# Rebalancing the attention front half: moving work from the vector engine to GpSimd and reordering the score, softmax and residual-statistics steps across the engines

A Trainium2 kernel in raw Bass, reviewed for correctness before it was run.

## The reference

~~~python
import numpy as np
import jax
import jax.numpy as jnp
def _softmax(x, axis=-1):
    return jax.nn.softmax(x, axis=axis)
def _gelu(x):
    return jax.nn.gelu(x, approximate=True)
def _silu(x):
    return jax.nn.silu(x)
def _sigmoid(x):
    return jax.nn.sigmoid(x)
def _layernorm(x, axis=-1, eps=1e-05):
    m = jnp.mean(x, axis=axis, keepdims=True)
    v = jnp.var(x, axis=axis, keepdims=True)
    return (x - m) / jnp.sqrt(v + eps)
def _scatter_add(tgt, idx, src, axis=0):
    return tgt.at[idx].add(src)
def _segment_sum(src, seg, n):
    return jax.ops.segment_sum(src, seg, n)
kernel_name = 'mk_lm_tower_d1_tok_ids512_r4_9d927a'
def setup_inputs(seed: int=0):
    np.random.seed(seed)
    _w = jnp.asarray
    def _rec_inputs():
        import jax
        import jax.numpy as jnp
        _rk = jax.random.key(seed)
        x = jax.random.randint(jax.random.fold_in(_rk, 1), (2, 2048), 0, 64, jnp.int32)
        return x
    x = _rec_inputs()
    def _L0_tok_setup():
        import jax, jax.numpy as jnp
        import numpy as np
        key = jax.random.key(seed)
        k1, k2 = jax.random.split(key)
        N_SYMBOLS, D = (64, 128)
        B, T = (64, 256)
        val = np.sqrt(3.0) * np.sqrt(2.0 / (N_SYMBOLS + D))
        weight = jax.random.uniform(k1, (N_SYMBOLS, D), jnp.float32, -val, val)
        x = jax.random.randint(k2, (B, T), 0, N_SYMBOLS, dtype=jnp.int64)
        end_ids = jnp.arange(2, dtype=jnp.int64)
        return {'weight': weight, 'x': x, 'end_ids': end_ids}
    _L0_tok_all = _L0_tok_setup()
    _L0_tok_in = {k: v for k, v in _L0_tok_all.items() if k in ('weight', 'end_ids')}
    del _L0_tok_all
    def _L0_attn_setup():
        import jax, jax.numpy as jnp
        import numpy as np
        EPS = 1e-05
        def _layernorm(x):
            mu = x.mean(axis=-1, keepdims=True)
            var = x.var(axis=-1, keepdims=True)
            return (x - mu) / jnp.sqrt(var + EPS)
        key = jax.random.key(seed)
        k1, k2, k3, k4, k5 = jax.random.split(key, 5)
        B, T, E, H = (8, 512, 128, 8)
        d = E // H
        return {'input1': jax.random.normal(k1, (B, T, E), dtype=jnp.float32), 'Wq': jax.random.normal(k2, (H, d), dtype=jnp.float32) * 0.1, 'Wk': jax.random.normal(k3, (H, d), dtype=jnp.float32) * 0.1, 'Wv': jax.random.normal(k4, (H, d, d), dtype=jnp.float32) * 0.1, 'Wm': jax.random.normal(k5, (E, E), dtype=jnp.float32) * 0.05}
    _L0_attn_all = _L0_attn_setup()
    _L0_attn_in = {k: v for k, v in _L0_attn_all.items() if k in ('Wq', 'Wk', 'Wv', 'Wm')}
    del _L0_attn_all
    def _L0_ffn_setup():
        import jax, jax.numpy as jnp
        import numpy as np
        D = 128
        E = 8
        K = 2
        EXP = 4
        LN_EPS = 1e-05
        key = jax.random.key(seed)
        ks = jax.random.split(key, 8)
        B, T = (8, 512)
        Dh = D * EXP
        x = jax.random.normal(ks[0], (B, T, D), dtype=jnp.float32)
        ln_g = jnp.ones((D,), dtype=jnp.float32)
        ln_b = jnp.zeros((D,), dtype=jnp.float32)
        lim_r = np.sqrt(6.0 / (D + E)).astype(np.float32)
        w_r = jax.random.uniform(ks[1], (E, D), dtype=jnp.float32, minval=-lim_r, maxval=lim_r)
        b_r = jnp.zeros((E,), dtype=jnp.float32)
        lim1 = np.sqrt(6.0 / (D + Dh)).astype(np.float32)
        W1 = jax.random.uniform(ks[2], (E, D, Dh), dtype=jnp.float32, minval=-lim1, maxval=lim1)
        b1 = jnp.zeros((E, Dh), dtype=jnp.float32)
        W2 = jax.random.uniform(ks[3], (E, Dh, D), dtype=jnp.float32, minval=-lim1, maxval=lim1)
        b2 = jnp.zeros((E, D), dtype=jnp.float32)
        return {'x': x, 'ln_g': ln_g, 'ln_b': ln_b, 'w_r': w_r, 'b_r': b_r, 'W1': W1, 'b1': b1, 'W2': W2, 'b2': b2}
    _L0_ffn_all = _L0_ffn_setup()
    _L0_ffn_in = {k: v for k, v in _L0_ffn_all.items() if k in ('ln_g', 'ln_b', 'w_r', 'b_r', 'W1', 'b1', 'W2', 'b2')}
    del _L0_ffn_all
    return {'x': x, 'L0_tok_weight': _L0_tok_in['weight'], 'L0_tok_end_ids': _L0_tok_in['end_ids'], 'L0_attn_Wq': _L0_attn_in['Wq'], 'L0_attn_Wk': _L0_attn_in['Wk'], 'L0_attn_Wv': _L0_attn_in['Wv'], 'L0_attn_Wm': _L0_attn_in['Wm'], 'L0_ffn_ln_g': _L0_ffn_in['ln_g'], 'L0_ffn_ln_b': _L0_ffn_in['ln_b'], 'L0_ffn_w_r': _L0_ffn_in['w_r'], 'L0_ffn_b_r': _L0_ffn_in['b_r'], 'L0_ffn_W1': _L0_ffn_in['W1'], 'L0_ffn_b1': _L0_ffn_in['b1'], 'L0_ffn_W2': _L0_ffn_in['W2'], 'L0_ffn_b2': _L0_ffn_in['b2']}
def reference(x, L0_tok_weight, L0_tok_end_ids, L0_attn_Wq, L0_attn_Wk, L0_attn_Wv, L0_attn_Wm, L0_ffn_ln_g, L0_ffn_ln_b, L0_ffn_w_r, L0_ffn_b_r, L0_ffn_W1, L0_ffn_b1, L0_ffn_W2, L0_ffn_b2):
    import jax
    import jax.numpy as jnp
    def _L0_tok_ref(weight, x, end_ids):
        import jax, jax.numpy as jnp
        import numpy as np
        emb = weight[x]
        end_vecs = weight[end_ids] * jnp.asarray(1.5, weight.dtype)
        B, T, D = emb.shape
        def step(carry, inp):
            vec, has = carry
            e_t, x_t = inp
            eq = x_t[:, None] == end_ids[None, :]
            is_end = eq.any(axis=1)
            idx = jnp.argmax(eq, axis=1)
            out = e_t + jnp.where((has & ~is_end)[:, None], vec, jnp.zeros((), e_t.dtype))
            new_vec = jnp.where(is_end[:, None], end_vecs[idx], vec)
            new_has = has | is_end
            return ((new_vec, new_has), out)
        init = (jnp.zeros((B, D), emb.dtype), jnp.zeros((B,), dtype=bool))
        _, outs = jax.lax.scan(step, init, (emb.transpose(1, 0, 2), x.T), reverse=True)
        return outs.transpose(1, 0, 2)
    def _L0_attn_ref(input1, Wq, Wk, Wv, Wm):
        import jax, jax.numpy as jnp
        import numpy as np
        EPS = 1e-05
        def _layernorm(x):
            mu = x.mean(axis=-1, keepdims=True)
            var = x.var(axis=-1, keepdims=True)
            return (x - mu) / jnp.sqrt(var + EPS)
        B, T, E = input1.shape
        H, d = Wq.shape
        xn = _layernorm(input1)
        xh = xn.reshape(B, T, H, d)
        Q = jnp.einsum('bthd,hd->bht', xh, Wq)
        K = jnp.einsum('bthd,hd->bht', xh, Wk)
        V = jnp.einsum('bthd,hde->bhte', xh, Wv)
        A = -(Q[:, :, :, None] - K[:, :, None, :]) ** 2
        P = jax.nn.softmax(A / d ** 0.5, axis=-1)
        O = jnp.einsum('bhts,bhse->bhte', P, V)
        head_result = O.transpose(0, 2, 1, 3).reshape(B, T, E)
        return head_result @ Wm + input1
    def _L0_ffn_ref(x, ln_g, ln_b, w_r, b_r, W1, b1, W2, b2):
        import jax, jax.numpy as jnp
        import numpy as np
        D = 128
        E = 8
        K = 2
        EXP = 4
        LN_EPS = 1e-05
        B, T, d = x.shape
        mu = jnp.mean(x, axis=-1, keepdims=True)
        var = jnp.mean(jnp.square(x - mu), axis=-1, keepdims=True)
        h = (x - mu) * jax.lax.rsqrt(var + LN_EPS) * ln_g + ln_b
        logits = jnp.einsum('btd,ed->bte', h, w_r) + b_r
        topk_vals, topk_idx = jax.lax.top_k(logits, K)
        gates = jax.nn.softmax(topk_vals, axis=-1)
        hf = h.reshape(B * T, d)
        hid = jax.nn.gelu(jnp.einsum('nd,edf->nef', hf, W1) + b1, approximate=False)
        expert_stack = jnp.einsum('nef,efd->ned', hid, W2) + b2
        idx_flat = topk_idx.reshape(B * T, K)
        gates_flat = gates.reshape(B * T, K)
        gathered = jnp.take_along_axis(expert_stack, idx_flat[:, :, None], axis=1)
        mixed = jnp.sum(gathered * gates_flat[:, :, None], axis=1).reshape(B, T, d)
        return x + mixed
    h = _L0_tok_ref(L0_tok_weight, x, L0_tok_end_ids)
    h = h + _L0_attn_ref(_layernorm(h, axis=-1), L0_attn_Wq, L0_attn_Wk, L0_attn_Wv, L0_attn_Wm)
    h = h + _L0_ffn_ref(_layernorm(h, axis=-1), L0_ffn_ln_g, L0_ffn_ln_b, L0_ffn_w_r, L0_ffn_b_r, L0_ffn_W1, L0_ffn_b1, L0_ffn_W2, L0_ffn_b2)
    return h
_drawn_inputs = setup_inputs
def setup_inputs(seed=0):
    import zlib
    import numpy as np
    out = dict(_drawn_inputs(seed))
    spreads = {'L0_ffn_ln_g': (1.0, 0.2),
     'L0_ffn_ln_b': (0.0, 0.1),
     'L0_ffn_b_r': (0.0, 0.359),
     'L0_ffn_b1': (0.0, 0.294),
     'L0_ffn_b2': (0.0, 0.1)}
    factors = {'L0_attn_Wq': 5.748, 'L0_attn_Wk': 6.091}
    for name, (base, spread) in spreads.items():
        noise = np.random.default_rng([zlib.crc32(name.encode()), seed]).standard_normal(out[name].shape)
        drawn = base * np.exp(spread * noise) if base else spread * noise
        out[name] = jnp.asarray(drawn.astype(out[name].dtype))
    for name, factor in factors.items():
        out[name] = (out[name] * factor).astype(out[name].dtype)
    return out
~~~

## The kernel before

This version passed the check below.

Parts that the change does not touch are left out, as marked.

~~~python
from contextlib import ExitStack
import numpy as np
import concourse.bass as bass
from concourse import mybir
F32 = mybir.dt.float32
F32R = mybir.dt.float32r
BF16 = mybir.dt.bfloat16
I32 = mybir.dt.int32
ALU = mybir.AluOpType
ACT = mybir.ActivationFunctionType
AX = mybir.AxisListType
P = 128
B, T, D = 2, 2048, 128
SYM = 64
STATES = 3
CLS = STATES * SYM
ROWS = B * CLS
NT = ROWS // P
H, HD = 8, 16
HA = HD + 1
VB = 2 * HA
LOW = 32
KR = LOW + B * H
Q_HI, Q_LO = 2 * LOW, 3 * LOW
E, DH = 8, 512
FT = DH // P
J = T // P
EPS = 1e-5
HALF = 64
PAIRS = H // 2
ABSENT = 1e18
BANK = 512
UNITS = NT * PAIRS
HT = 2 * B
def build(nc, x, weight, end_ids, columns, wv, wm, b_r, w1, ffn_columns, b2, w2, out):
    ctx = ExitStack()
    with ctx:
        def sb(name, shape, dt=F32):
            return ctx.enter_context(nc.sbuf_tensor(name, shape, dt))
        def sem(name):
            return ctx.enter_context(nc.semaphore(name))
        ps = ctx.enter_context(nc.psum_tensor("ps", [P, 8, BANK], F32))
# ... lines 43 to 93 left out
        cls_dram = nc.dram_tensor("cls_dram", [1, B * J * P], BF16).ap()
# ... lines 95 to 250 left out
        BK_QUERY, BK_KEY, BK_CLS = 4, 3, 2
        DIRECT_BANKS = (0, 1)
        TURNED_BANKS = (2, 4, 5)
        NEAR_BANKS = (3, 2, 1)
        O_BANKS = (7, 6)
        CHAIN_BANKS = (3, 0, 3)
        ROUTE_BANKS = (4, 5, 4)
        FIRST_BANKS = (1, 2, 6)
        FIRST_DOWN = (7, 5, 4)
        TILE_COLS = (slice(0, P), slice(P, 2 * P), slice(HALF, HALF + P))
        HOT_RUN = J // 2
        HOT_STEPS = HT * J // HOT_RUN
        Y_GROUPS = B * J // 2
        OUTPUTS = [(0, 1), (1, 1)] + [(g, 2) for g in range(2, Y_GROUPS - 2, 2)] + [(Y_GROUPS - 2, 1), (Y_GROUPS - 1, 1)]
        SMALL = 3
# ... lines 266 to 273 left out
        EARLY = E // 2
# ... lines 275 to 286 left out
        def _(sp):
            sp.dma_start(x_i[:], x.rearrange("b (p j) -> p b j", p=P)).then_inc(x_in, 16)
            sp.dma_start(emb[:], weight).then_inc(emb_in, 16)
            sp.dma_start(wv_rows[:], wv).then_inc(wv_in, 16)
            for i in range(4):
                sp.dma_start(w1_f[:, 2 * i:2 * i + 2, :],
# ... lines 293 to 309 left out
        def _(pool):
# ... lines 311 to 315 left out
            def settle():
                pool.wait_ge(pool_step, n)
            G = nc.gpsimd
            step(G.memset(ident[:], 0.0))
            G.memset(kq_cols[:], 0.0).then_inc(kq_zero, 1)
            G.memset(query_side[:].bitcast(F32), 0.0).then_inc(query_zero, 1)
            step(G.memset(head_mask[:], 1.0))
            settle()
            G.affine_select(out=ident[:], in_=ident[:], compare_op=ALU.not_equal, fill=1.0,
# ... lines 325 to 327 left out
            G.iota(iota_row[:], pattern=[[1, SYM]], base=0, channel_multiplier=0,
                   allow_small_or_imprecise_dtypes=True).then_inc(iota_ready, 1)
            step(G.affine_select(out=head_mask[:], in_=head_mask[:], compare_op=ALU.is_ge, fill=0.0,
                                 base=0, pattern=[[-HD, H]], channel_multiplier=1))
            settle()
            G.affine_select(out=head_mask[:], in_=head_mask[:], compare_op=ALU.is_ge, fill=0.0,
                            base=HD - 1, pattern=[[HD, H]], channel_multiplier=-1).then_inc(mask_ready, 1)
            G.iota(iota_code[:], pattern=[[1, STATES]], base=0, channel_multiplier=0,
                   allow_small_or_imprecise_dtypes=True).then_inc(iota_ready, 1)
            step(G.memset(neg_half[:], -0.5))
            step(G.memset(batch_sel[:, 0], 1.0))
            step(G.memset(batch_sel[:, 1], 0.0))
# ... lines 340 to 347 left out
            step(G.affine_select(out=batch_sel[:, 0:3, 1], in_=batch_sel[:, 0:3, 1], compare_op=ALU.is_ge, fill=0.0,
                                 base=-STATES, pattern=[[0, 3], [0, H]], channel_multiplier=1))
            step(G.affine_select(out=own_batch[:, 0:1], in_=own_batch[:, 0:1], compare_op=ALU.is_ge, fill=0.0,
                                 base=STATES - 1, pattern=[[0, 1]], channel_multiplier=-1))
            step(G.affine_select(out=own_batch[:, 1:2], in_=own_batch[:, 1:2], compare_op=ALU.is_ge, fill=0.0,
                                 base=-STATES, pattern=[[0, 1]], channel_multiplier=1))
            for b in range(B):
                step(G.affine_select(out=state_absent[:], in_=state_absent[:], compare_op=ALU.not_equal,
                                     fill=ABSENT, base=-STATES * b, pattern=[[-1, STATES]],
                                     channel_multiplier=1))
                settle()
            G.affine_select(out=before[:], in_=before[:], compare_op=ALU.is_gt, fill=0.0, base=0,
                            pattern=[[1, E], [-1, E]], channel_multiplier=0).then_inc(select_ready, 1)
            step(G.memset(keys_hl[:].bitcast(F32), 0.0))
            settle()
            G.memset(keys_hl[Q_HI:Q_HI + H].bitcast(F32), -1.0).then_inc(key_zero, 1)
            G.memset(keys_hl[Q_LO:Q_LO + H].bitcast(F32), -1.0).then_inc(key_zero, 1)
            pool.wait_ge(key_zero, 2)
            pool.wait_ge(var_ready, 1)
            G.tensor_tensor(rstd[:, 1, 0:2], var[:, 1, 0:2], neg_half[:, 0:2], ALU.pow).then_inc(rstd_ready, 1)
            def low_w1(e):
                pool.wait_ge(w1_hi_ready, e)
                G.tensor_tensor(w1_lo[:, e], w1_f[:, e], w1_hi[:, e].bitcast(F32), ALU.subtract).then_inc(w1_lo_ready, 1)
            def root(i, k):
                pool.wait_ge(var3_ready, 2 * i + 2 - k)
                G.tensor_tensor(rstd3[:, i, k:k + 1], var3[:, i, k:k + 1], neg_half[:, 0:1],
                                ALU.pow).then_inc(rstd3_ready, 1)
            pool.wait_ge(var_ready, 2)
            G.tensor_tensor(rstd[:, 0], var[:, 0], neg_half[:], ALU.pow).then_inc(rstd_ready, 1)
            def weigh_counts():
                pool.wait_ge(values_copied, 2)
                pool.wait_ge(row_masks, 2)
                step(G.tensor_tensor(count_half[:], count[:].unsqueeze(2)
                                     .to_broadcast([P, B * STATES, 2]), half_of_row[:].unsqueeze(1)
                                     .to_broadcast([P, B * STATES, 2]), ALU.mult))
                settle()
                pool.wait_ge(value_zero, 1)
                for b in range(B):
                    G.tensor_copy(v_cnt[:, :, :, b * VB:(b + 1) * VB].rearrange("p s k (m e) -> p s k m e", m=2)[..., HD],
                                  count_half[:, b * STATES:(b + 1) * STATES].unsqueeze(2)
                                  .to_broadcast([P, STATES, PAIRS, 2])).then_inc(v_ready, 1)
            def weigh_values(b):
                heads_of = [P, PAIRS, 2, HD]
                for st in range(STATES):
                    G.tensor_tensor(v_cnt[:, st, :, b * VB:(b + 1) * VB].rearrange("p k (m e) -> p k m e", m=2)[..., 0:HD],
                                    v_rows[:, st * D:(st + 1) * D].rearrange("p (k m e) -> p k m e", k=PAIRS, m=2),
                                    count_half[:, b * STATES + st].unsqueeze(1).unsqueeze(3).to_broadcast(heads_of),
                                    ALU.mult).then_inc(v_ready, 1)
            weigh_counts()
            weigh_values(0)
            weigh_values(1)
            pool.wait_ge(base_coef, 1)
            for i in range(NT):
                G.tensor_scalar(u_h0[:, i], h0[:, i], base_scale[:, i:i + 1], base_shift[:, i:i + 1], ALU.mult,
                                ALU.add).then_inc(u_ready, 1)
            pool.wait_ge(side_ready, PAIRS - 1)
            pool.wait_ge(last_side, 2)
            for e in range(1, E):
                low_w1(e)
            for i in range(NT):
                root(i, 1)
                root(i, 0)
        @block.scalar
        def _(act):
            act.dma_start(ends_i[:], end_ids.to_broadcast([P, 2])).then_inc(end_in, 16)
            act.dma_start(cols[:], columns).then_inc(cols_in, 16)
            for dst, src in ((wm_sb[:], wm), (br_row[:], b_r.to_broadcast([P, E])), (ffn_cols[:], ffn_columns)):
                act.dma_start(dst, src).then_inc(small_in, 16)
            act.wait_ge(ident_ready, 2)
            nc.scalar.activation(warm[:], iota_part[:], ACT.Exp, scale=-1.0)
            act.wait_ge(query_zero, 1)
            act.wait_ge(row_masks, 1)
            nc.scalar.activation(query_side[0:KR].rearrange("p (b q) -> p b q", b=B),
                                 batch_of_row[0:KR].unsqueeze(2).to_broadcast([KR, B, CLS]), ACT.Copy).then_inc(batch_rows, 1)
            nc.scalar.activation(v_cnt[:, :, :, B * VB:P].rearrange("p s k n -> p (s k) n"),
                                 ident[:, 0:P - B * VB].unsqueeze(1).to_broadcast([P, STATES * PAIRS, P - B * VB]),
                                 ACT.Copy, scale=0.0).then_inc(value_zero, 1)
            for n, (a, z) in enumerate(((0, 2), (2, 3))):
                act.wait_ge(h0_done, n + 1)
                nc.scalar.activation(h0[:, a:z], ps[:, BK_H0, a * D:z * D].rearrange("p (t d) -> p t d", d=D),
                                     ACT.Copy).then_inc(h0_ready, 1)
            def high_w1(e):
                act.wait_ge(w1_in[e // 2], 16)
                nc.scalar.activation(w1_hi[:, e], w1_f[:, e], ACT.Copy).then_inc(w1_hi_ready, 1)
            def squares(n):
                k, st = n // STATES, n % STATES
                act.wait_ge(turned_done, n + 1)
                nc.scalar.activation(prob[:, k, st], turned_bank(n), ACT.Square, scale=0.5).then_inc(square_ready, 1)
            def spread_near(i):
                act.wait_ge(closest_ready, PAIRS * (i + 1))
                nc.scalar.activation(near[:, i], closest[:, i].unsqueeze(2).to_broadcast([P, H, SYM]), ACT.Square,
                                     scale=0.5).then_inc(near_ready, 1)
            def exps(i, k):
                act.wait_ge(shift_ready, i * PAIRS + k + 1)
                p = prob[:, k, :, tile(i)]
                nc.scalar.activation(p, p, ACT.Exp, scale=-1.0).then_inc(prob_ready, 1)
            def turn_heads(i):
                act.wait_ge(headst_done, i + 1)
                nc.scalar.activation(heads_t[:, i], ps[:, att_bank(i), 2 * P:3 * P], ACT.Copy).then_inc(headst_ready, 1)
# ... lines 447 to 463 left out
            high_w1(6)
            act.wait_ge(clsrow_done, 1)
            nc.scalar.activation(cls_row[:], ps[0:B * J, BK_CLS, 0:P], ACT.Copy).then_inc(clsrow_ready, 1)
            high_w1(7)
            def spread_keys(h):
                act.wait_ge(key_split, 2)
                nc.scalar.activation(key_side[:, :, h], keys_hl[:].bitcast(F32), ACT.Copy,
                                     scale=head_of_row[:, h:h + 1]).then_inc(last_side, 1)
            spread_keys(H - 2)
            spread_keys(H - 1)
            act.wait_ge(count_done, 1)
            nc.scalar.activation(count[:], ps[:, BK_CNT, 256:256 + B * STATES], ACT.Copy).then_inc(values_copied, 1)
            act.wait_ge(v_done, 1)
            nc.scalar.activation(v_rows[:], ps[:, BK_QV, 0:STATES * D], ACT.Copy).then_inc(values_copied, 1)
            act.wait_ge(cols_in, 16)
            for n in range(5):
                squares(n)
            spread_near(0)
            for n in range(5, 11):
                squares(n)
            exps(0, 0)
            squares(11)
            exps(0, 1)
            spread_near(1)
            exps(0, 2)
            exps(0, 3)
            exps(1, 0)
            exps(1, 1)
            spread_near(2)
            exps(1, 2)
            exps(1, 3)
            turn_heads(0)
            for k in range(PAIRS):
                exps(2, k)
            take_residual(0)
            nc.scalar.activation(warm2[:], iota_part[:], ACT.Gelu)
            act.wait_ge(small_in, 16 * SMALL)
            def first_gelu(i, f):
                act.wait_ge(first_done, i + 1)
                nc.scalar.activation(hid[:, 0, f, tile(i)], ps[:, FIRST_BANKS[i], f * P:(f + 1) * P], ACT.Gelu,
                                     bias=b1_col[:, 0, f:f + 1]).then_inc(first_ready, 1)
            turn_heads(1)
            take_rows(0)
            take_residual(1)
            turn_heads(2)
            first_gelu(0, 0)
            first_gelu(0, 1)
            first_gelu(0, 2)
            first_gelu(0, 3)
            take_residual(2)
            take_rows(1)
            take_rows(2)
            for f in range(FT):
                first_gelu(1, f)
            for f in range(FT):
                first_gelu(2, f)
            for e in range(1, E):
                for f in range(FT):
                    n = (e - 1) * FT + f
                    if n == FT:
                        act.wait_ge(gap_ready, 1)
                        nc.scalar.activation(pair_tanh[:], pair_gap[:], ACT.Tanh).then_inc(tanh_ready, 1)
                    act.wait_ge(up_done, n + 1)
# ... lines 527 to 536 left out
        def _(dve):
# ... lines 538 to 544 left out
            V = nc.vector
# ... lines 546 to 548 left out
            V.tensor_reduce(batch_of_row[:], ident[:].rearrange("p (j b h) -> p b j h", b=B, h=H), AX.XY,
                            ALU.add).then_inc(row_masks, 1)
            step(V.tensor_reduce(head_of_row[:], ident[:].rearrange("p (j h) -> p h j", h=H), AX.X, ALU.add))
            V.tensor_reduce(half_of_row[:], ident[:].rearrange("p (m c) -> p m c", m=2), AX.X, ALU.add).then_inc(row_masks, 1)
            dve.wait_ge(end_in, 16)
            step(V.tensor_copy(ends_f[:], ends_i[:]))
# ... lines 555 to 562 left out
            settle()
            step(V.tensor_scalar(no_end[:], code[:], 0.0, None, ALU.is_equal))
            settle()
            for b in range(B):
                V.tensor_tensor_scan(local[:, b, ::-1], no_end[:, b, ::-1], code[:, b, ::-1], 0.0,
                                     ALU.mult, ALU.add).then_inc(total_ready, 1)
            for s, k in ((1, 1), (2, 0)):
                step(V.tensor_scalar(end_hot[:, s:s + 1], iota_part[0:SYM], ends_f[0:SYM, k:k + 1], 1.5,
# ... lines 571 to 573 left out
            V.tensor_tensor(gather[:], ident[0:SYM, 0:SYM].unsqueeze(1).to_broadcast(blocks),
                            end_hot[:].unsqueeze(2).to_broadcast(blocks), ALU.add).then_inc(gather_ready, 1)
            def hot_symbols(q):
                c = slice(q * J // 4, (q + 1) * J // 4)
# ... lines 578 to 582 left out
            settle()
            step(V.tensor_scalar(total_none[:], total_row[:], 0.0, None, ALU.is_equal))
            settle()
            V.tensor_tensor_scan(carry_row[:, 0:P][:, ::-1], total_none[:, ::-1], total_row[:, ::-1], 0.0,
                                 ALU.mult, ALU.add).then_inc(carry_ready, 1)
            dve.wait_ge(iota_ready, 2)
            hot_symbols(0)
# ... lines 590 to 592 left out
            for b in range(B):
                step(V.tensor_tensor_scan(final[:, b, ::-1], no_end[:, b, ::-1], code[:, b, ::-1],
                                          carry[:, b:b + 1], ALU.mult, ALU.add))
            settle()
            step(V.tensor_tensor(state[:], final[:], no_end[:], ALU.mult))
            settle()
            codes = [P, J, B, STATES]
            V.tensor_tensor(hot_code[:], state[:].rearrange("p b j -> p j b").unsqueeze(3).to_broadcast(codes),
                            iota_code[:].unsqueeze(1).unsqueeze(1).to_broadcast(codes), ALU.is_equal).then_inc(code_ready, 1)
            dve.wait_ge(h0_ready, 1)
            for i in range(2):
                V.bn_stats(stats[:, i], h0[:, i]).then_inc(moments_done, 1)
            dve.wait_ge(moments_done, 2)
            for i in range(2):
                step(V.bn_aggr(mv[:, i], stats[:, i]))
            settle()
            V.tensor_scalar(var[:, 1, 0:2], mv[:, 0:2, 1], 1.0 + EPS, EPS * EPS, ALU.mult, ALU.add).then_inc(var_ready, 1)
            hot_symbols(1)
            dve.wait_ge(cols_in, 16)
            dve.wait_ge(mask_ready, 1)
            dve.wait_ge(kq_zero, 1)
            V.tensor_scalar(kq_cols[:, 0:2, 0:B * H].rearrange("p g (b h) -> p g b h", b=B),
                            head_mask[:].unsqueeze(1).unsqueeze(1).to_broadcast([P, 2, B, H]), wk_col, None,
                            ALU.mult).then_inc(kq_ready, 1)
            V.tensor_scalar(kq_cols[:, 2:4, 0:H], head_mask[:].unsqueeze(1).to_broadcast([P, 2, H]), wq_col, None,
                            ALU.mult).then_inc(kq_ready, 1)
            hot_symbols(2)
            dve.wait_ge(rstd_ready, 1)
            for i in range(2):
                V.tensor_scalar(xn[:, i], h0[:, i], mv[:, i, 0:1], rstd[:, 1, i:i + 1], ALU.subtract,
                                ALU.mult).then_inc(xn_ready, 1)
            hot_symbols(3)
            dve.wait_ge(wv_in, 16)
            V.tensor_tensor(wv_diag[:].rearrange("p (h e) -> p h e", h=H), wv_rows[:].unsqueeze(1).to_broadcast([P, H, HD]),
                            head_mask[:].unsqueeze(2).to_broadcast([P, H, HD]), ALU.mult).then_inc(diag_ready, 1)
            dve.wait_ge(xnt_done, 1)
            V.tensor_copy(xn_t[:], ps[:, BK_XNT, 0:2 * P]).then_inc(xnt_ready, 1)
            V.scalar_tensor_tensor(out=cls[:], in0=state[:], scalar=float(SYM), in1=x_f[:], op0=ALU.mult,
                                   op1=ALU.add).then_inc(cls_ready, 1)
            dve.wait_ge(h0_ready, 2)
            step(V.bn_stats(stats[:, 2], h0[:, 2]))
            settle()
            step(V.bn_aggr(mv[:, 2], stats[:, 2]))
            settle()
            V.tensor_scalar(var[:, 0], mv[:, :, 1], EPS, None, ALU.add).then_inc(var_ready, 1)
            dve.wait_ge(select_ready, 1)
            dve.wait_ge(countrow_done, 1)
            counts = [B * STATES, 2, SYM]
            V.tensor_scalar(count_row[:], ps[0:B * STATES, BK_CNT, 128:128 + SYM].unsqueeze(1).to_broadcast(counts),
                            own_batch[:, 0:1], None, ALU.mult).then_inc(countrow_ready, 1)
            dve.wait_ge(countrow_ready, 1)
            V.scalar_tensor_tensor(out=count_row[:], in0=ps[0:B * STATES, BK_CNT, 128 + SYM:128 + 2 * SYM].unsqueeze(1)
                                   .to_broadcast(counts), scalar=own_batch[:, 1:2], in1=count_row[:], op0=ALU.mult,
                                   op1=ALU.add).then_inc(countrow_ready, 1)
            dve.wait_ge(countrow_ready, 2)
            step(V.tensor_scalar(is_absent[:], count_row[:, 0], 0.0, None, ALU.is_equal))
            settle()
            pens = [B * STATES, STATES, SYM]
            V.tensor_tensor(penalty[:], is_absent[:].unsqueeze(1).to_broadcast(pens),
                            state_absent[:].unsqueeze(2).to_broadcast(pens), ALU.mult).then_inc(penalty_ready, 1)
            dve.wait_ge(query_split, 1)
            V.tensor_tensor(query_side[Q_LO:Q_LO + H].rearrange("p (b q) -> p b q", b=B),
                            ps[Q_LO:Q_LO + H, BK_QUERY, 0:CLS].unsqueeze(1).to_broadcast([H, B, CLS]),
                            query_side[Q_LO:Q_LO + H].bitcast(F32).rearrange("p (b q) -> p b q", b=B),
                            ALU.subtract).then_inc(query_split, 1)
            def residual_coefficients():
                dve.wait_ge(rstd_ready, 2)
                step(V.tensor_scalar(base_scale[:], rstd[:, 0], 1.0, None, ALU.add))
                V.scalar_tensor_tensor(out=base_shift[:], in0=mv[:, :, 0], scalar=-1.0, in1=rstd[:, 0], op0=ALU.mult,
                                       op1=ALU.mult).then_inc(base_coef, 1)
            dve.wait_ge(keyrow_done, 1)
# ... lines 664 to 670 left out
            def spread_keys(k):
                pair = [P, STATES, 2, SYM]
                V.tensor_tensor(key_side[:, :, 2 * k:2 * k + 2], keys_hl[:].bitcast(F32).unsqueeze(2).to_broadcast(pair),
                                head_of_row[:, 2 * k:2 * k + 2].unsqueeze(1).unsqueeze(3).to_broadcast(pair),
                                ALU.mult).then_inc(side_ready, 1)
            def closest_keys(i, k):
                n = i * PAIRS + k
                dve.wait_ge(direct_done, n + 1)
                V.tensor_reduce(closest[:, i, 2 * k:2 * k + 2],
                                direct_bank(n).rearrange("p (s m c) -> p m s c", s=STATES, m=2), AX.XY, ALU.min,
                                apply_absolute_value=True).then_inc(closest_ready, 1)
            def shift(i, k):
                dve.wait_ge(square_ready, STATES * (k + 1))
                dve.wait_ge(neart_done, i + 1)
# ... lines 685 to 687 left out
            def class_ids():
                for t, a, z, own, first in ((0, 0, P, 1, 0), (1, 0, HALF, 1, P), (1, HALF, P, 0, -1), (2, 0, HALF, 0, -1),
                                            (2, HALF, P, 1, -HALF), (3, 0, P, 1, HALF)):
                    step(V.tensor_scalar(hot_id[a:z, t:t + 1], iota_part[a:z], float(own), float(first), ALU.mult,
                                         ALU.add))
            def normalise_heads(i):
                dve.wait_ge(o_done, PAIRS * (i + 1))
                o = (ps[:, O_BANKS[i % 2]].rearrange("p (k n) -> p k n", k=PAIRS)[:, :, 0:B * VB]
                     .rearrange("p k (b m e) -> p b k m e", b=B, m=2))
                rows = ((0, P, i // 2),) if i != 1 else ((0, HALF, 0), (HALF, P, 1))
                for a, z, b in rows:
                    step(V.reciprocal(rden[a:z, i], o[a:z, b, :, :, HD]))
                settle()
                for a, z, b in rows:
                    V.tensor_tensor(heads[a:z, i], o[a:z, b, :, :, 0:HD], rden[a:z, i].unsqueeze(3)
                                    .to_broadcast([z - a, PAIRS, 2, HD]), ALU.mult).then_inc(heads_ready, 1)
            def residual(i):
                dve.wait_ge(att_done, i + 1)
                V.bn_stats(stats3[:, i], ps[:, att_bank(i), 3 * P:4 * P]).then_inc(mean_read, 1)
                dve.wait_ge(mean_read, i + 1)
                step(V.bn_aggr(mv3[:, i], stats3[:, i]))
                settle()
                V.tensor_scalar(var3[:, i, 1:2], mv3[:, i, 1:2], 1.0 + EPS, EPS * EPS, ALU.mult, ALU.add).then_inc(var3_ready, 1)
                V.tensor_scalar(var3[:, i, 0:1], mv3[:, i, 1:2], EPS, None, ALU.add).then_inc(var3_ready, 1)
            def double_norm(i):
                dve.wait_ge(rstd3_ready, 2 * i + 1)
                dve.wait_ge(h1_ready, i + 1)
                V.tensor_scalar(hn[:, i], h1[:, i], mv3[:, i, 0:1], rstd3[:, i, 1:2], ALU.subtract, ALU.mult).then_inc(hn_ready, 1)
            def split_rows(i):
                c = slice(i * P, (i + 1) * P)
                dve.wait_ge(hnt_ready, i + 1)
                V.tensor_copy(hn_hi[:, c], hn_t[:, c]).then_inc(hn_split, 1)
                dve.wait_ge(hn_split, 2 * i + 1)
                V.tensor_tensor(hn_lo[:, c], hn_t[:, c], hn_hi[:, c].bitcast(F32), ALU.subtract).then_inc(hn_split, 1)
            def read_logits(i):
                dve.wait_ge(logit_done, i + 1)
                V.tensor_tensor(logit[:, i], ps[:, ROUTE_BANKS[i], P:P + E], br_row[:], ALU.add).then_inc(logit_read, 1)
            def base_rows(i):
                dve.wait_ge(rstd3_ready, 2 * i + 2)
                step(V.tensor_scalar(acc[:, i], h1[:, i], mv3[:, i, 0:1], rstd3[:, i, 0:1], ALU.subtract, ALU.mult))
                settle()
                V.tensor_tensor(acc[:, i], h1[:, i], acc[:, i], ALU.add).then_inc(acc_step, 1)
            spread_keys(0)
            spread_keys(1)
            residual_coefficients()
            spread_keys(2)
            for u in range(2 * PAIRS):
                closest_keys(u // PAIRS, u % PAIRS)
            for k in range(3):
                shift(0, k)
            closest_keys(2, 0)
            closest_keys(2, 1)
            shift(0, 3)
            closest_keys(2, 2)
            shift(1, 0)
            shift(1, 1)
            closest_keys(2, 3)
            shift(1, 2)
            normalise_heads(0)
            shift(1, 3)
            for k in range(PAIRS):
                shift(2, k)
            dve.wait_ge(small_in, 16 * SMALL)
            residual(0)
            normalise_heads(1)
            double_norm(0)
            base_rows(0)
            normalise_heads(2)
            residual(1)
            split_rows(0)
            double_norm(1)
            residual(2)
            read_logits(0)
            split_rows(1)
            double_norm(2)
            base_rows(1)
# ... lines 764 to 774 left out
            settle()
            step(V.tensor_tensor(above[:], above[:], tie, ALU.add))
            settle()
            step(V.tensor_reduce(rank[:], above[:], AX.X, ALU.add))
            settle()
            step(V.scalar_tensor_tensor(out=pair_logit[:], in0=rank[:], scalar=2.0, in1=logit[:], op0=ALU.is_lt,
                                        op1=ALU.mult))
            step(V.tensor_scalar(pair_half[:], rank[:], 2.0, 0.5, ALU.is_lt, ALU.mult))
            settle()
            step(V.tensor_reduce(pair_sum[:, :, 0], pair_logit[:], AX.X, ALU.add))
            settle()
            V.scalar_tensor_tensor(out=pair_gap[:], in0=pair_sum[:].to_broadcast([P, NT, E]), scalar=-0.5, in1=logit[:],
                                   op0=ALU.mult, op1=ALU.add).then_inc(gap_ready, 1)
            base_rows(2)
            dve.wait_ge(tanh_ready, 1)
            step(V.scalar_tensor_tensor(out=gate[:], in0=pair_tanh[:], scalar=1.0, in1=pair_half[:], op0=ALU.add, op1=ALU.mult))
            def weigh_bias(e, i):
                dve.wait_ge(acc_step, bias_step(e, i) - NT)
                V.scalar_tensor_tensor(out=acc[:, i], in0=b2_rows[:, e], scalar=gate[:, i, e:e + 1], in1=acc[:, i],
                                       op0=ALU.mult, op1=ALU.add).then_inc(acc_step, 1)
            def weigh(e, i):
                dve.wait_ge(down_done, e * NT + i + 1)
                dve.wait_ge(acc_step, weigh_step(e, i) - NT)
                V.scalar_tensor_tensor(out=acc[:, i], in0=ps[:, down_bank(e, i), 0:D], scalar=gate[:, i, e:e + 1],
                                       in1=acc[:, i], op0=ALU.mult, op1=ALU.add).then_inc(acc_step, 1)
            def make_table(i):
                dve.wait_ge(acc_step, weigh_step(E - 1, i))
# ... lines 802 to 804 left out
            def one_hot(g):
# ... lines 806 to 808 left out
                V.tensor_scalar(hot[:, t, j:j + HOT_RUN], cls_all[:, k:k + HOT_RUN],
                                hot_id[:, t:t + 1], None, ALU.is_equal).then_inc(hot_out, 1)
            settle()
            dve.wait_ge(b2_in, 16)
# ... lines 813 to 826 left out
            for g in range(Y_GROUPS):
                dve.wait_ge(y_hi, g + 1)
                dst = y[:, g * 2 // J, g * 2 % J:g * 2 % J + 2]
                V.tensor_tensor(dst, ps[:, g % 8, :].rearrange("p (j k d) -> p j k d", j=2, k=2)[:, :, 1], dst,
                                ALU.add).then_inc(y_ready, 1)
        @block.tensor
        def _(pe):
            M = nc.tensor.matmul
# ... lines 835 to 851 left out
            nc.tensor.transpose(ps[:, BK_XNT, 2 * P:2 * P + B], carry_row[:, 1:P + 1],
                                ident[0:B, 0:B]).then_inc(carry_done, 1)
            pe.wait_ge(h0_ready, 1)
            embed(2).then_inc(h0_done, 1)
            pe.wait_ge(code_ready, 1)
# ... lines 857 to 863 left out
            pe.wait_ge(xnt_ready, 1)
            pe.wait_ge(kq_ready, 2)
            kq = kq_cols[:].rearrange("p g n -> p (g n)")
            pe.wait_ge(h0_ready, 2)
            M(ps[:, BK_QUERY, 0:CLS], kq, xn_t[:, 0:CLS], start=True, stop=True).then_inc(queryrow_done, 1)
            M(ps[:, BK_KEY, 0:CLS], kq, xn_t[:, 0:CLS], start=True, stop=False)
# ... lines 870 to 878 left out
            def values():
                pe.wait_ge(diag_ready, 1)
                pe.wait_ge(twice_ready, 1)
                for st in range(STATES):
                    mm = M(ps[:, BK_QV, st * D:(st + 1) * D], xn_twice[:, st].rearrange("p m c -> p (m c)"), wv_diag[:],
                           start=True, stop=True)
                mm.then_inc(v_done, 1)
            def wait_side(k):
                if k < PAIRS - 1:
                    pe.wait_ge(side_ready, k + 1)
                else:
                    pe.wait_ge(last_side, 2)
            def direct(n):
                i, k = n // PAIRS, n % PAIRS
                if i == 0:
                    wait_side(k)
# ... lines 895 to 902 left out
            def turned(n):
# ... lines 904 to 913 left out
                M(turned_bank(n), key_side[:, st, 2 * k:2 * k + 2].rearrange("p m c -> p (m c)"), query_side[:],
                  start=True, stop=True).then_inc(turned_done, 1)
            def turn_near(i):
                pe.wait_ge(near_ready, i + 1)
                if i == 0:
                    pe.wait_ge(key_split, 2)
                elif i == 1:
                    pe.wait_ge(square_ready, PAIRS * STATES - 2)
                for k in range(PAIRS):
                    mm = nc.tensor.transpose(ps[:, NEAR_BANKS[i], k * P:(k + 1) * P],
                                             near[:, i, 2 * k:2 * k + 2].rearrange("p m c -> p (m c)"), ident[:])
                mm.then_inc(neart_done, 1)
            def weighted(i, k):
                pe.wait_ge(prob_ready, i * PAIRS + k + 1)
                if i == 0 and k == 0:
                    pe.wait_ge(clsrow_ready, 1)
# ... lines 930 to 936 left out
            def turn_back(i):
                pe.wait_ge(heads_ready, heads_parts(i))
                if i == 0:
                    pe.wait_ge(shift_ready, PAIRS)
                elif i == 2:
                    pe.wait_ge(h1_ready, 1)
# ... lines 943 to 953 left out
                if i == 2:
                    pe.wait_ge(logit_read, 1)
                nc.tensor.transpose(ps[:, ROUTE_BANKS[i], 0:P], hn[:, i], ident[:]).then_inc(hnt_done, 1)
            def route(i):
                pe.wait_ge(hnt_ready, i + 1)
                M(ps[:, ROUTE_BANKS[i], P:P + E], hn_t[:, i * P:(i + 1) * P], wr_t, start=True, stop=True).then_inc(logit_done, 1)
            values()
            for n in range(8):
                direct(n)
                turned(n)
            turn_near(0)
            turned(8)
            direct(8)
            turned(9)
            turned(10)
            direct(9)
            turned(11)
            weighted(0, 0)
            direct(10)
            weighted(0, 1)
            turn_near(1)
            direct(11)
            weighted(0, 2)
            weighted(0, 3)
            weighted(1, 0)
            turn_near(2)
            weighted(1, 1)
            turn_back(0)
            weighted(1, 2)
            output(0)
            weighted(1, 3)
            weighted(2, 0)
            weighted(2, 1)
            weighted(2, 2)
            turn_back(1)
            turn_rows(0)
            weighted(2, 3)
            output(1)
            def first_up(i, f):
                if f == 0:
                    pe.wait_ge(hnt_ready, i + 1)
# ... lines 995 to 1080 left out
def kernel(**inputs):
# ... lines 1082 to 1084 left out
    laid = {
# ... lines 1086 to 1088 left out
        "columns": np.stack([pre[k].reshape(P) for k in ("L0_attn_Wq", "L0_attn_Wk", "L0_ffn_ln_g", "L0_ffn_ln_b")], 1),
        "wv": pre["L0_attn_Wv"].reshape(P, HD),
        "wm": pre["L0_attn_Wm"],
        "b_r": pre["L0_ffn_b_r"].reshape(1, E),
# ... lines 1093 to 1099 left out
    for name, a in laid.items():
        a = np.ascontiguousarray(a)
        arrays[f"in_{name}"] = a
        args.append(nc.dram_tensor(f"in_{name}", a.shape, mybir.dt.from_np(a.dtype), kind="ExternalInput").ap())
    args.append(nc.dram_tensor("out_y", (B, T, D), F32, kind="ExternalOutput").ap())
# ... lines 1105 to 1108 left out
~~~

## The change

The change shortens the vector engine's path to the first attention scores. The masked query/key columns and the block-diagonal value weight are now built on GpSimd, and the third tile's layernorm moments and the residual coefficients are deferred until they are needed. The scalar, vector and tensor queues are reordered so that the second query tile's nearest-key row is spread, turned and subtracted sooner, interleaved with the last squares and exponentials of the first tile. The low halves of the expert weights fill GpSimd's waiting time.

~~~diff
--- before.py
+++ after.py
@@ -362,19 +362,28 @@
             settle()
             G.memset(keys_hl[Q_HI:Q_HI + H].bitcast(F32), -1.0).then_inc(key_zero, 1)
             G.memset(keys_hl[Q_LO:Q_LO + H].bitcast(F32), -1.0).then_inc(key_zero, 1)
             pool.wait_ge(key_zero, 2)
+            pool.wait_ge(cols_in, 16)
+            pool.wait_ge(mask_ready, 1)
+            pool.wait_ge(kq_zero, 1)
+            G.tensor_scalar(kq_cols[:, 0:2, 0:B * H].rearrange("p g (b h) -> p g b h", b=B),
+                            head_mask[:].unsqueeze(1).unsqueeze(1).to_broadcast([P, 2, B, H]), wk_col, None,
+                            ALU.mult).then_inc(kq_ready, 1)
+            G.tensor_scalar(kq_cols[:, 2:4, 0:H], head_mask[:].unsqueeze(1).to_broadcast([P, 2, H]), wq_col, None,
+                            ALU.mult).then_inc(kq_ready, 1)
             pool.wait_ge(var_ready, 1)
             G.tensor_tensor(rstd[:, 1, 0:2], var[:, 1, 0:2], neg_half[:, 0:2], ALU.pow).then_inc(rstd_ready, 1)
+            pool.wait_ge(wv_in, 16)
+            G.tensor_tensor(wv_diag[:].rearrange("p (h e) -> p h e", h=H), wv_rows[:].unsqueeze(1).to_broadcast([P, H, HD]),
+                            head_mask[:].unsqueeze(2).to_broadcast([P, H, HD]), ALU.mult).then_inc(diag_ready, 1)
             def low_w1(e):
                 pool.wait_ge(w1_hi_ready, e)
                 G.tensor_tensor(w1_lo[:, e], w1_f[:, e], w1_hi[:, e].bitcast(F32), ALU.subtract).then_inc(w1_lo_ready, 1)
             def root(i, k):
                 pool.wait_ge(var3_ready, 2 * i + 2 - k)
                 G.tensor_tensor(rstd3[:, i, k:k + 1], var3[:, i, k:k + 1], neg_half[:, 0:1],
                                 ALU.pow).then_inc(rstd3_ready, 1)
-            pool.wait_ge(var_ready, 2)
-            G.tensor_tensor(rstd[:, 0], var[:, 0], neg_half[:], ALU.pow).then_inc(rstd_ready, 1)
             def weigh_counts():
                 pool.wait_ge(values_copied, 2)
                 pool.wait_ge(row_masks, 2)
                 step(G.tensor_tensor(count_half[:], count[:].unsqueeze(2)
@@ -395,15 +404,20 @@
                                     ALU.mult).then_inc(v_ready, 1)
             weigh_counts()
             weigh_values(0)
             weigh_values(1)
+            pool.wait_ge(side_ready, PAIRS - 1)
+            pool.wait_ge(last_side, 2)
+            for e in range(1, 5):
+                low_w1(e)
+            pool.wait_ge(var_ready, 2)
+            G.tensor_tensor(rstd[:, 0], var[:, 0], neg_half[:], ALU.pow).then_inc(rstd_ready, 1)
+            low_w1(5)
             pool.wait_ge(base_coef, 1)
             for i in range(NT):
                 G.tensor_scalar(u_h0[:, i], h0[:, i], base_scale[:, i:i + 1], base_shift[:, i:i + 1], ALU.mult,
                                 ALU.add).then_inc(u_ready, 1)
-            pool.wait_ge(side_ready, PAIRS - 1)
-            pool.wait_ge(last_side, 2)
-            for e in range(1, E):
+            for e in range(6, E):
                 low_w1(e)
             for i in range(NT):
                 root(i, 1)
                 root(i, 0)
@@ -478,14 +492,16 @@
             act.wait_ge(cols_in, 16)
             for n in range(5):
                 squares(n)
             spread_near(0)
-            for n in range(5, 11):
+            for n in range(5, 9):
                 squares(n)
             exps(0, 0)
+            squares(9)
+            spread_near(1)
+            exps(0, 1)
+            squares(10)
             squares(11)
-            exps(0, 1)
-            spread_near(1)
             exps(0, 2)
             exps(0, 3)
             exps(1, 0)
             exps(1, 1)
@@ -503,10 +519,10 @@
                 nc.scalar.activation(hid[:, 0, f, tile(i)], ps[:, FIRST_BANKS[i], f * P:(f + 1) * P], ACT.Gelu,
                                      bias=b1_col[:, 0, f:f + 1]).then_inc(first_ready, 1)
             turn_heads(1)
             take_rows(0)
+            turn_heads(2)
             take_residual(1)
-            turn_heads(2)
             first_gelu(0, 0)
             first_gelu(0, 1)
             first_gelu(0, 2)
             first_gelu(0, 3)
@@ -607,35 +623,18 @@
                 step(V.bn_aggr(mv[:, i], stats[:, i]))
             settle()
             V.tensor_scalar(var[:, 1, 0:2], mv[:, 0:2, 1], 1.0 + EPS, EPS * EPS, ALU.mult, ALU.add).then_inc(var_ready, 1)
             hot_symbols(1)
-            dve.wait_ge(cols_in, 16)
-            dve.wait_ge(mask_ready, 1)
-            dve.wait_ge(kq_zero, 1)
-            V.tensor_scalar(kq_cols[:, 0:2, 0:B * H].rearrange("p g (b h) -> p g b h", b=B),
-                            head_mask[:].unsqueeze(1).unsqueeze(1).to_broadcast([P, 2, B, H]), wk_col, None,
-                            ALU.mult).then_inc(kq_ready, 1)
-            V.tensor_scalar(kq_cols[:, 2:4, 0:H], head_mask[:].unsqueeze(1).to_broadcast([P, 2, H]), wq_col, None,
-                            ALU.mult).then_inc(kq_ready, 1)
             hot_symbols(2)
             dve.wait_ge(rstd_ready, 1)
             for i in range(2):
                 V.tensor_scalar(xn[:, i], h0[:, i], mv[:, i, 0:1], rstd[:, 1, i:i + 1], ALU.subtract,
                                 ALU.mult).then_inc(xn_ready, 1)
             hot_symbols(3)
-            dve.wait_ge(wv_in, 16)
-            V.tensor_tensor(wv_diag[:].rearrange("p (h e) -> p h e", h=H), wv_rows[:].unsqueeze(1).to_broadcast([P, H, HD]),
-                            head_mask[:].unsqueeze(2).to_broadcast([P, H, HD]), ALU.mult).then_inc(diag_ready, 1)
             dve.wait_ge(xnt_done, 1)
             V.tensor_copy(xn_t[:], ps[:, BK_XNT, 0:2 * P]).then_inc(xnt_ready, 1)
             V.scalar_tensor_tensor(out=cls[:], in0=state[:], scalar=float(SYM), in1=x_f[:], op0=ALU.mult,
                                    op1=ALU.add).then_inc(cls_ready, 1)
-            dve.wait_ge(h0_ready, 2)
-            step(V.bn_stats(stats[:, 2], h0[:, 2]))
-            settle()
-            step(V.bn_aggr(mv[:, 2], stats[:, 2]))
-            settle()
-            V.tensor_scalar(var[:, 0], mv[:, :, 1], EPS, None, ALU.add).then_inc(var_ready, 1)
             dve.wait_ge(select_ready, 1)
             dve.wait_ge(countrow_done, 1)
             counts = [B * STATES, 2, SYM]
             V.tensor_scalar(count_row[:], ps[0:B * STATES, BK_CNT, 128:128 + SYM].unsqueeze(1).to_broadcast(counts),
@@ -726,23 +725,31 @@
                 dve.wait_ge(rstd3_ready, 2 * i + 2)
                 step(V.tensor_scalar(acc[:, i], h1[:, i], mv3[:, i, 0:1], rstd3[:, i, 0:1], ALU.subtract, ALU.mult))
                 settle()
                 V.tensor_tensor(acc[:, i], h1[:, i], acc[:, i], ALU.add).then_inc(acc_step, 1)
+            def last_moments():
+                dve.wait_ge(h0_ready, 2)
+                step(V.bn_stats(stats[:, 2], h0[:, 2]))
+                settle()
+                step(V.bn_aggr(mv[:, 2], stats[:, 2]))
+                settle()
+                V.tensor_scalar(var[:, 0], mv[:, :, 1], EPS, None, ALU.add).then_inc(var_ready, 1)
             spread_keys(0)
             spread_keys(1)
-            residual_coefficients()
             spread_keys(2)
             for u in range(2 * PAIRS):
                 closest_keys(u // PAIRS, u % PAIRS)
             for k in range(3):
                 shift(0, k)
             closest_keys(2, 0)
             closest_keys(2, 1)
+            last_moments()
+            shift(1, 0)
             shift(0, 3)
             closest_keys(2, 2)
-            shift(1, 0)
             shift(1, 1)
             closest_keys(2, 3)
+            residual_coefficients()
             shift(1, 2)
             normalise_heads(0)
             shift(1, 3)
             for k in range(PAIRS):
@@ -968,13 +975,13 @@
             turned(10)
             direct(9)
             turned(11)
             weighted(0, 0)
+            turn_near(1)
+            weighted(0, 1)
             direct(10)
-            weighted(0, 1)
-            turn_near(1)
+            weighted(0, 2)
             direct(11)
-            weighted(0, 2)
             weighted(0, 3)
             weighted(1, 0)
             turn_near(2)
             weighted(1, 1)
~~~

## The check

The check is the build for the chip, then a run in the instruction-level simulator with its race detector on. The run must end, and the outputs must be finite and agree with the reference within bounds. The ways it can end:

A. it passes
B. a data race: two accesses to the same memory (SBUF, PSUM or DRAM) that nothing orders, a PSUM bank conflict among them
C. a semaphore race: a wait that different increments can meet, or an increment or clear that is not ordered with a wait and can change what the wait sees
D. deadlock or hang: instructions wait on each other for ever, whether the build finds the cycle, the simulator stops, or the run times out
E. NaN or inf turns up in an output or on the way
F. wrong values: finite, but they differ from the reference by more than the check allows
G. a read of memory that was never written or still holds another tile's data, or an access out of bounds
H. the build refuses the kernel: no space, an operand or instruction that the hardware rules do not allow, or a check of the builder such as low-precision accumulation
I. the chip stops the program with an error

## The review, before the run

**Moved to GpSimd: `kq_cols`, `wv_diag`.** The operands are `head_mask` (Pool, `mask_ready`), `cols` (`cols_in` 16), the zeroed `kq_cols` (`kq_zero`) and `wv_rows` (`wv_in` 16). Each has a wait directly in front of its use. PE still waits `kq_ready` 2 and `diag_ready` 1, and there are still two and one increments. No operand is in PSUM, and GpSimd already runs `tensor_scalar` with column scalars for `u_h0`. Safe.

**`var`/`rstd`.** `var_ready` still goes 1, then 2, and Pool's two `pow` operations wait for 1 and 2 in that order. `last_moments()` carries its own `h0_ready` 2 wait and its own settles. `residual_coefficients()` follows it and waits `rstd_ready` 2. Between its two `pow` operations, Pool needs `wv_in`, `values_copied`, `row_masks`, `value_zero`, `side_ready`, `last_side` and `w1_hi_ready` up to 4, all produced earlier. `u_h0` still waits `base_coef`. No cycle.

**`low_w1`.** The calls cover 1..4, 5, 6..7 in rising order, so seven increments in the old order.

**Bank 2 for `turn_near(1)`.** `NEAR_BANKS[1]` is 2, also the first of three `TURNED_BANKS`. With the banks taken in rotation, its last user is `turned(9)`. The wait `square_ready >= PAIRS * STATES - 2 = 10` covers `squares(9)`, which Act now issues just before `spread_near(1)`. `turned(11)` needs only `squares(8)` for its bank, and that precedes `exps(0, 0)`. Safe.

**PE order.** `direct(10)` and `direct(11)` now follow `weighted(0, 1)` and `weighted(0, 2)`. Those need `exps(0, 1)` and `exps(0, 2)`, hence `shift_ready` 2 and 3, both available before DVE blocks on `closest_keys(2, 2)`. DVE's `shift(1, 0)` needs `neart_done` 2, which follows `weighted(0, 0)`. No deadlock.

**`turn_heads(2)` before `take_residual(1)`.** `turn_back(2)` waits `h1_ready` 1, so it needs only `take_residual(0)`. This would hang if PE ran `turn_rows(1)` before `turn_back(2)`. That order is in omitted lines and leaves some doubt.

**`shift_ready`: least trust.** This one counter stands for a fixed order of shifts. Act's `exps(i, k)` does `act.wait_ge(shift_ready, i * PAIRS + k + 1)` and then works in place on `prob[:, k, :, tile(i)]`. That formula needs DVE to issue the shifts in the order (0,0), (0,1), (0,2), (0,3), (1,0).

DVE now issues three shifts of tile 0, then `last_moments()`, `shift(1, 0)`, `shift(0, 3)`. Taking one increment per shift, as the wait formula implies:

- (0,0) gives 1, (0,1) gives 2, (0,2) gives 3.
- (1,0) gives 4.
- (0,3) gives 5.
- (1,1) gives 6.

`exps(0, 3)` waits for 0·4 + 3 + 1 = 4, and `shift(1, 0)` now meets that. It may therefore start while `shift(0, 3)` is only starting or still writing `prob[:, 3, :, 0:128]`. `exps(1, 0)` waits for 5 and is covered, as are later pairs.

No other edge closes the gap. `shift(0, 3)` waits `square_ready` 12, which orders it after Act's `squares(11)`, not against the exponential. Act's preceding `exps(0, 2)` waits only for 3. The later `prob_ready` orders PE after the exponential and says nothing about the shift. Vector and scalar are independent instruction streams ordered only by semaphores (the Trainium skill, "Trainium Architecture — The Big Picture").

Both instructions read and write the same SBUF bytes, so this is a data race. With unlucky timing the exponential takes the unshifted square, or the subtraction lands on an exponential. All increments of `shift_ready` come from one in-order queue, so which increment meets the wait is fixed. That makes it a data race rather than a semaphore race.

`turn_back(0)` also waits `shift_ready >= PAIRS`, intended to release bank 3 after `shift(0, 3)`. It is still protected because `heads_ready` comes from `normalise_heads(0)`, later on DVE.

**Numerics and shapes.** Expressions and operand shapes are the same as before. Only engine and order change.

Chances: A 3%, B 88%, C 3%, D 3%, E 0.5%, F 1%, G 0.5%, H 1%, I 0%.

Forecast: B

## The result

The version failed with a data race.

~~~text
RaceCondition: Single-core race (core 0)
READ(prob) without proper synchronization with prior op WRITE(prob) which is Activation instruction #39, but this READ is only synchronized with Activation instructions through #37.
Prior Instruction I-267 : ACT Activation wait:S[turned_done]>=11 out=[dt.float32@prob_set+3840:[[4608, 128], [1, 384]]] in=[dt.float32@ps_set+2048:[[4096, 128], [1, 384]], 0, 0.5, 0] func=ActivationFunctionType.Square  update:S[square_ready]++1
Current Instruction I-273 : ACT Activation wait:S[shift_ready]>=4 out=[dt.float32@prob_set+3456:[[4608, 128], [384, 3], [1, 128]]] in=[dt.float32@prob_set+3456:[[4608, 128], [384, 3], [1, 128]], 0, -1, 0] func=ActivationFunctionType.Exp  update:S[prob_ready]++1
~~~

## The repair

A later version passed the same check. Against the failing version:

~~~diff
--- before.py
+++ after.py
@@ -737,20 +737,20 @@
             spread_keys(1)
             spread_keys(2)
             for u in range(2 * PAIRS):
                 closest_keys(u // PAIRS, u % PAIRS)
             for k in range(3):
                 shift(0, k)
             closest_keys(2, 0)
             closest_keys(2, 1)
             last_moments()
+            shift(0, 3)
             shift(1, 0)
-            shift(0, 3)
             closest_keys(2, 2)
             shift(1, 1)
             closest_keys(2, 3)
             residual_coefficients()
             shift(1, 2)
             normalise_heads(0)
             shift(1, 3)
             for k in range(PAIRS):
                 shift(2, k)
~~~

## Why

The cause is the swapped order of two calls on the vector engine: `shift(1, 0)` now comes before `shift(0, 3)`. One semaphore, `shift_ready`, counts all shifts, and the scalar engine decodes the count by position: `exps(i, k)` does `act.wait_ge(shift_ready, i * PAIRS + k + 1)`. With `PAIRS` = 4, `exps(0, 3)` waits for 4. In the failing order the calls (0,0), (0,1), (0,2), (1,0) bring the count to 4, and (0,3) would bring it to 5. The wait for 4 is therefore met by the wrong shift.

The message fits this. A partition's row of `prob` has 4 pairs × 3 states × 384 columns = 4608 elements.

- **Current instruction:** it reads and writes at 3456 = 3 × 1152, 3 states by 128 columns, with `S[shift_ready]>=4`. That is `exps(0, 3)`.
- **Prior instruction:** it writes 384 elements at 3840 = 3456 + 384, which is pair 3, state 1. It waits `S[turned_done]>=11`, so it is `squares(10)`.

The tool thus names a pair on one engine: the square that fills the score, and the exponential that reads it. Queue order alone does not satisfy the checker here. The order was meant to travel through the shift: `squares(11)` raises `square_ready` to 12, `shift(0, 3)` waits `STATES * (k + 1)` = 12, and its increment releases the exponential.

With `shift(1, 0)` in that place the chain is weaker. Its own `square_ready` wait is only 3. Its `neart_done` 2 comes from `turn_near(1)`, which waits for `near_ready` 2 (from `spread_near(1)`) and `square_ready` 10. The scalar queue runs `spread_near(1)`, `exps(0, 1)`, `squares(10)`. If the tool's numbers count consecutive activations and `squares(10)` is #39, `spread_near(1)` is #37, exactly the "through #37" of the message.

The same wrong count leaves `exps(0, 3)` unordered with `shift(0, 3)` itself. The run stopped at its first report, so no run above shows that pair. That the shift writes the same part of `prob` is inferred from the exponential's in-place use and its wait; the shift's operation is in lines left out.

The repair moves one line: `shift(0, 3)` goes back in front of `shift(1, 0)`. Count 4 is then reached only after `shift(0, 3)`, which has waited for all twelve squares. Count 5 belongs to `shift(1, 0)`, as `exps(1, 0)` expects. Both the reported pair and the shift/exponential pair are ordered again, so this cures the fault rather than silencing the check.

Everything else in the change stays in the passing version and is not the cause: the work moved to GpSimd, `last_moments()`, the later `residual_coefficients()`, the `low_w1` split, the scalar and tensor reorderings and the moved `turn_heads(2)`. The later place of `squares(10)` and `squares(11)` on the scalar queue probably decides which pair the tool names first. With the old scalar order, `spread_near(1)` came after `squares(11)`, so the `near_ready` chain would have covered the squares, while the shift/exponential pair would still be open (not run).

The evidence does not settle why the tool names the square rather than the shift, nor what values the failing version would have produced.

## On a chip

Yes, probably: the vector and scalar engines run independently and only a semaphore orders them (the Trainium skill, "Trainium Architecture — The Big Picture"), so `exps(0, 3)` could read scores that `shift(0, 3)` has not yet changed or is still changing, and finite wrong probabilities could follow without an error. This rests on that page and on the inferred in-place write of the shift. For the pair the tool named, a square and an exponential on the scalar engine with two activations between them, nothing shown says whether the chip would read stale data.

## The review in hindsight

The review was right in letter and in cause. The deciding step was writing down the value of `shift_ready` after each call in the new order, "(1,0) gives 4", "(0,3) gives 5", and setting it against the 4 that `exps(0, 3)` waits for. It also chose data race over semaphore race for a sound reason: all increments come from one in-order queue.

What it missed is a second pair. It wrote that `shift(0, 3)` waits `square_ready` 12, "which orders it after Act's `squares(11)`, not against the exponential", and looked no further at the squares. It did not ask whether squares and exponential, though on one engine, need an edge. That edge also ran through `shift(0, 3)`. Following `shift(1, 0)` back through `neart_done` 2 and `near_ready` 2 stops at `spread_near(1)`, ahead of `squares(10)` in the scalar queue, and `squares(10)` with `exps(0, 3)` is the pair the checker reported.

## What to carry to other kernels

When a reorder touches instructions that increment one shared counter, list the counter's value after each increment in the new order and compare it with every wait that decodes the count by an index formula. A wait can be met on time and still stand for the wrong producer. Check too what the lost edge carried along: a same-engine read after write may have been ordered only by going out to another engine and back, and here the race detector reported it once that path was cut.
